# A change to a kernel

A Trainium2 kernel in Tile for eight cores. Each change is traced through the code before it is run; then its result is given, and at the end why.

## The inputs

From the reference program:

~~~python
kernel_name = 'mk_flamingo_gated_d1_seqx_r4_0d0f90'
~~~

The reference program's inputs, by name, type and shape, before any split over the cores:

~~~text
x: bfloat16 [32, 256, 256]
ctx_1024: bfloat16 [32, 256, 256]
g_xattn: bfloat16 [1]
g_ffn: bfloat16 [1]
L0_xattn_igate_w: bfloat16 [8, 768]
L0_xattn_igate_b: bfloat16 [8]
L0_xattn_fgate_w: bfloat16 [8, 768]
L0_xattn_fgate_b: bfloat16 [8]
L0_xattn_ln_scale: bfloat16 [256]
L0_ffn_W_fc: bfloat16 [1024, 256]
L0_ffn_W_proj: bfloat16 [256, 1024]
~~~

## The kernel

This version passes the check below.

~~~python
import math
import numpy as np
import concourse.bass as bass
import concourse.tile as tile
from concourse import mybir
from concourse.masks import make_identity
from concourse.libnrt import (
    PhysicalAddress,
    get_dma_mask_from_physical,
    logical_to_physical_core_id,
)
AF = mybir.ActivationFunctionType
ALU = mybir.AluOpType
F32 = mybir.dt.float32
BF16 = mybir.dt.bfloat16
PSUM = bass.MemoryType.PSUM
NB = 4
NH = 8
D = 256
S = 256
P = 128
FF = 1024
STEPS = 5
LIF_POOL = 2
EPSN = math.sqrt(32.0) * 1e-6
def input_shard_spec():
    return {
        "x": (("core_a", "core_b", "hbm"), None, None),
        "ctx_1024": (("core_a", "core_b", "hbm"), None, None),
    }
def _lif_thresholds():
    f = np.float32
    def count(y):
        mem = f(0)
        c = 0
        for _ in range(STEPS):
            r = f(1) if mem - f(1) > 0 else f(0)
            mem = f(f(0.9) * mem) + f(y) - r
            c += 1 if mem - f(1) > 0 else 0
        return c
    th = []
    for i in range(1, STEPS + 1):
        lo, hi = 0.0, 4.0
        for _ in range(60):
            mid = 0.5 * (lo + hi)
            if count(f(mid)) >= i:
                hi = mid
            else:
                lo = mid
        th.append(lo)
    return th
def kernel(tc, ins, outs):
    nc = tc.nc
    V, A, G, T, SP = nc.vector, nc.scalar, nc.gpsimd, nc.tensor, nc.sync
    x, ctx = ins["x"], ins["ctx_1024"]
    wi, wf = ins["L0_xattn_igate_w"], ins["L0_xattn_fgate_w"]
    bi, bfg = ins["L0_xattn_igate_b"], ins["L0_xattn_fgate_b"]
    lns, wfc, wpj = ins["L0_xattn_ln_scale"], ins["L0_ffn_W_fc"], ins["L0_ffn_W_proj"]
    gx, gf = ins["g_xattn"], ins["g_ffn"]
    out = outs[0]
    th = _lif_thresholds()
    from contextlib import ExitStack
    ET = mybir.EngineType
    with ExitStack() as es:
        cst = es.enter_context(tc.tile_pool(name="cst", bufs=1))
        wk = es.enter_context(tc.tile_pool(name="wk", bufs=2))
        psA = es.enter_context(tc.tile_pool(name="psA", bufs=2, space=PSUM))
        psF = es.enter_context(tc.tile_pool(name="psF", bufs=2, space=PSUM))
        psV = es.enter_context(tc.tile_pool(name="psV", bufs=1, space=PSUM))
        psY = es.enter_context(tc.tile_pool(name="psY", bufs=1, space=PSUM))
        mine = cst.tile([P, NB, 2, D], BF16, name="mine")
        recv = cst.tile([P, NB, 7, 2, D], BF16, name="recv")
        tcc = es.enter_context(tc.collective(replica_groups=[list(range(8))], shared_outs=[recv[:]], sems=NB + 1))
        def deliver(k, b, i0, i1):
            rows = slice(P * i0, P * i1)
            for arm in tc.SwitchCoreId([ET.Pool, ET.SP], n=256):
                rank = arm.logical % 8
                if rank:
                    root = logical_to_physical_core_id(arm.logical - rank, arm.node_id_4, trn_type="TRN2")
                    pa = PhysicalAddress.from_phys(root)
                    mask = get_dma_mask_from_physical(arm.pa.phys, root)
                    tcc.remote_dma(recv[:, b, rank - 1, i0:i1], mine[:, b, i0:i1], remote_sem=tcc.sems[k], pid=pa.pnc,
                                   routing_id=pa.rid, dma_engine_mask=mask)
                else:
                    total = 0
                    for r in range(1, 8):
                        p = logical_to_physical_core_id(arm.logical + r, arm.node_id_4, trn_type="TRN2")
                        total += bin(get_dma_mask_from_physical(p, arm.pa.phys)).count("1")
                    SP.dma_start(out=out[b, rows].rearrange("(i p) d -> p i d", p=P), in_=mine[:, b, i0:i1])
                    if k == 0:
                        tcc.wait_entry_barrier(synchronizes=[recv[:]])
                    tcc.wait_inc(tcc.sems[k], total, acquire=[recv[:, b, :, i0:i1]])
                    for r in range(1, 8):
                        SP.dma_start(out=out[NB * r + b, rows].rearrange("(i p) d -> p i d", p=P), in_=recv[:, b, r - 1, i0:i1])
        A.preload_act_table_set("natural_log_exp_and_others")
        xs = cst.tile([P, NB, 2, D], BF16, name="xs")
        cx = cst.tile([P, NB, 2, D], BF16, name="cx")
        wst = cst.tile([16, 769], BF16, name="wst")
        gst = cst.tile([P, 2], BF16, name="gst")
        lnst = cst.tile([P, D], BF16, name="lnst")
        wfs = cst.tile([P, 8, D], BF16, name="wfs")
        wps = cst.tile([P, 2, FF], BF16, name="wps")
        for b in range(NB):
            SP.dma_start(out=xs[:, b], in_=x[b].rearrange("(i p) d -> p i d", p=P))
            A.dma_start(out=cx[:, b], in_=ctx[b].rearrange("(i p) d -> p i d", p=P))
        SP.dma_start(out=wst[0:8, 0:768], in_=wi[:, :])
        SP.dma_start(out=wst[8:16, 0:768], in_=wf[:, :])
        SP.dma_start(out=wst[0:8, 768:769], in_=bi[:].unsqueeze(1))
        SP.dma_start(out=wst[8:16, 768:769], in_=bfg[:].unsqueeze(1))
        SP.dma_start(out=gst[:, 0:1], in_=gx[:].unsqueeze(0).to_broadcast([P, 1]))
        SP.dma_start(out=gst[:, 1:2], in_=gf[:].unsqueeze(0).to_broadcast([P, 1]))
        SP.dma_start(out=lnst[:], in_=lns[:].unsqueeze(0).to_broadcast([P, D]))
        SP.dma_start(out=wfs[:], in_=wfc[:, :].rearrange("(c p) d -> p c d", p=P))
        SP.dma_start(out=wps[:], in_=wpj[:, :].rearrange("(c p) f -> p c f", p=P))
        idb = cst.tile([P, P], BF16, name="idb")
        make_identity(nc, idb[:])
        eps5 = cst.tile([P, 1], F32, name="eps5")
        V.memset(eps5[:], 1e-5)
        ln32 = cst.tile([P, 1], F32, name="ln32")
        V.memset(ln32[:], 0.5 * math.log(32.0))
        zz = cst.tile([P, 256], BF16, name="zz")
        V.memset(zz[:], 0.0)
        wT = cst.tile([P, 4, 2, 32], BF16, name="wT")
        V.memset(wT[:], 0.0)
        va = cst.tile([P, NB, 2, NH, 33], BF16, name="va")
        V.memset(va[:, :, :, :, 32:33], 1.0)
        pm = cst.tile([P, 4, P], BF16, name="pm")
        V.memset(pm[:], 0.0)
        MT = cst.tile([P, 4, P], BF16, name="MT")
        V.memset(MT[:], 0.0)
        sel = cst.tile([16, 2, P], BF16, name="sel")
        G.memset(sel[:], 0.0)
        selv = sel[:].rearrange("p g (b z) -> p g b z", b=4)[:, :, :, 0:8]
        G.affine_select(selv, selv, pattern=[[-8, 2], [0, 4], [-1, 8]], compare_op=ALU.not_equal, fill=1.0, base=0, channel_multiplier=1)
        xn = cst.tile([P, NB, 2, D], BF16, name="xn")
        mv1 = cst.tile([P, 8, 2], F32, name="mv1")
        rs1 = cst.tile([P, 8], F32, name="rs1")
        def xnorm(e, b, i):
            j = 2 * b + i
            e.tensor_scalar(xn[:, b, i], xs[:, b, i], mv1[:, j, 0:1], rs1[:, j : j + 1], op0=ALU.subtract, op1=ALU.mult)
        def const_a():
            for k in range(4):
                v = pm[:, k].rearrange("p (r b h k) -> p r b h k", r=4, b=4, h=2)[:, :, :, :, k]
                G.affine_select(v, v, pattern=[[-1, 4], [-32, 4], [-4, 2]], compare_op=ALU.not_equal,
                                fill=(-1.0 if k == 0 else 1.0), base=0, channel_multiplier=1)
        m4 = cst.tile([P, 4, 8], F32, name="m4")
        c4 = cst.tile([P, 32], F32, name="c4")
        def const_b():
            G.memset(m4[:], 1.0)
            G.affine_select(m4[:], m4[:], pattern=[[-32, 4], [-4, 8]], compare_op=ALU.is_ge, fill=0.0, base=0, channel_multiplier=1)
            G.affine_select(m4[:], m4[:], pattern=[[32, 4], [4, 8]], compare_op=ALU.is_ge, fill=0.0, base=3, channel_multiplier=-1)
            G.memset(c4[:], 0.0)
            G.affine_select(c4[:], c4[:], pattern=[[-4, 32]], compare_op=ALU.not_equal, fill=1.0, base=0, channel_multiplier=1)
        I4 = cst.tile([P, 32], BF16, name="I4")
        def const_c():
            for r in range(4):
                rg = slice(32 * r, 32 * r + 32)
                G.affine_select(MT[rg], MT[rg], pattern=[[32, 4], [-1, P]], compare_op=ALU.is_ge, fill=-1e30, base=0, channel_multiplier=1)
        def vcopy(b, i):
            G.tensor_copy(va[:, b, i, :, 0:32], cx[:, b, i].rearrange("p (h e) -> p h e", h=NH))
        const_a()
        idf = cst.tile([P, P], F32, name="idf")
        make_identity(nc, idf[:])
        const_b()
        mk = cst.tile([P, 8], F32, name="mk")
        c0 = cst.tile([P, 2], F32, name="c0")
        bia = cst.tile([P, 2], F32, name="bia")
        tg = cst.tile([P, 2], F32, name="tg")
        kap = cst.tile([P, 1], F32, name="kap")
        sv = cst.tile([P, D], F32, name="sv")
        wcm = cst.tile([16, 512], BF16, name="wcm")
        xnT = cst.tile([P, 2, NB, S], BF16, name="xnT")
        cT = cst.tile([P, 2, NB, S], BF16, name="cT")
        st1 = cst.tile([P, 8, 6], F32, name="st1")
        L = cst.tile([P, 256], BF16, name="L")
        Rb = cst.tile([P, 256], BF16, name="Rb")
        R = cst.tile([P, NB, 2, 256], BF16, name="R")
        em = cst.tile([P, 2, NB, NH], F32, name="em")
        wfT = cst.tile([P, 2, FF], BF16, name="wfT")
        wpT = cst.tile([P, 8, D], BF16, name="wpT")
        def stats(b):
            for i in range(2):
                V.bn_stats(st1[:, 2 * b + i], xs[:, b, i])
            for i in range(2):
                V.bn_aggr(mv1[:, 2 * b + i], st1[:, 2 * b + i])
            A.activation(rs1[:, 2 * b : 2 * b + 2], mv1[:, 2 * b : 2 * b + 2, 1], AF.Ln, bias=eps5[:])
            A.activation(rs1[:, 2 * b : 2 * b + 2], rs1[:, 2 * b : 2 * b + 2], AF.Exp, scale=-0.5)
        def tposes(src, dst, b, eng):
            pt = psF.tile([P, 2, S], BF16, name="pt", tag="f")
            for i in range(2):
                for c in range(2):
                    T.transpose(pt[:, c, 128 * i : 128 * i + 128], src[:, b, i, 128 * c : 128 * c + 128], idb[:])
            if eng is A:
                A.copy(dst[:, :, b], pt[:])
            else:
                V.tensor_copy(dst[:, :, b], pt[:])
        pg = [None]
        def gates(b, cs_):
            for c in cs_:
                src = xnT if c < 2 else cT
                for g in range(2):
                    for bb in b:
                        T.matmul(pg[0][32 * bb : 32 * bb + 32, g, 0:256], wT[:, c, g], src[:, c % 2, bb], start=(c == 2), stop=(c == 1),
                                 tile_position=(0, 32 * bb))
        jk = psY.tile([P, 512], F32, name="jk", tag="y")
        def junk(n):
            for _ in range(n):
                T.matmul(jk[:, 0:256], zz[:, 0:128], zz[:], start=True, stop=True)
        def ffn_w(k):
            pt = psF.tile([P, 8, 128], BF16, name="pt", tag="f")
            c = k % 2
            for f in range(8):
                T.transpose(pt[:, f], wfs[:, f, 128 * c : 128 * c + 128] if k < 2 else wps[:, c, 128 * f : 128 * f + 128], idb[:])
            if k < 2:
                A.copy(wfT[:, c], pt[:].rearrange("p f q -> p (f q)"))
            else:
                A.copy(wpT[:, :, 128 * c : 128 * c + 128], pt[:])
        with tc.manual_schedule(engines={ET.PE, ET.Activation, ET.DVE, ET.Pool}):
            junk(15)
            stats(0)
            tposes(cx, cT, 0, A)
            junk(2)
            stats(1)
            tposes(cx, cT, 1, A)
            junk(2)
            xnorm(V, 0, 0)
            xnorm(V, 0, 1)
            stats(2)
            tposes(xn, xnT, 0, A)
            junk(2)
            V.tensor_copy(wcm[:, 0:256], wst[:, 0:256])
            V.tensor_tensor(wcm[:, 256:512], wst[:, 256:512], wst[:, 512:768], ALU.add)
            xnorm(V, 1, 0)
            xnorm(V, 1, 1)
            tposes(cx, cT, 2, A)
            pw = psV.tile([P, 4, 16], BF16, name="pw", tag="v")
            for c in range(4):
                T.transpose(pw[:, c], wcm[:, 128 * c : 128 * c + 128], idb[0:16, 0:16])
            junk(2)
            stats(3)
            tposes(xn, xnT, 1, A)
            V.tensor_copy(wT[:, :, :, 0:8], pw[:].rearrange("p c (g h) -> p c g h", g=2))
            junk(2)
            tposes(cx, cT, 3, A)
            xnorm(V, 2, 0)
            xnorm(V, 2, 1)
            xnorm(V, 3, 0)
            xnorm(V, 3, 1)
            pg[0] = psA.tile([P, 2, 512], F32, name="pg", tag="att")
            gates(range(4), (2, 3))
            tposes(xn, xnT, 2, A)
            junk(2)
            gates(range(3), (0, 1))
            tposes(xn, xnT, 3, V)
            pb = psV.tile([P, 2], F32, name="pb", tag="v")
            for g in range(2):
                T.matmul(pb[:, g : g + 1], sel[:, g], wst[:, 768:769], start=True, stop=True)
            junk(3)
            gates((3,), (0, 1))
            V.tensor_copy(bia[:], pb[:])
            V.tensor_reduce(mk[:], m4[:].rearrange("p q j -> p j q"), axis=mybir.AxisListType.X, op=ALU.add)
            V.tensor_reduce(c0[:, 0:1], c4[:], axis=mybir.AxisListType.X, op=ALU.add)
            V.tensor_scalar(c0[:, 1:2], c0[:, 0:1], -1.0, 1.0, op0=ALU.mult, op1=ALU.add)
            for r in range(4):
                rg = slice(32 * r, 32 * r + 32)
                G.tensor_copy(I4[rg], idb[rg, 32 * r : 32 * r + 32])
            for i in range(2):
                vcopy(0, i)
            const_c()
            for b in range(1, NB):
                for i in range(2):
                    vcopy(b, i)
            zi, zf = pg[0][:, 0, 0:256], pg[0][:, 1, 0:256]
            mz = wk.tile([P, 256], F32, name="mz", bufs=1)
            ab = wk.tile([P, 256], F32, name="ab", bufs=1)
            cs = wk.tile([P, 256], F32, name="cs", bufs=1)
            a = wk.tile([P, 256], F32, name="a", bufs=1)
            m = wk.tile([P, 256], BF16, name="m", bufs=1)
            hi = wk.tile([P, 3, 256], BF16, name="hi", bufs=1)
            ffn_w(0)
            junk(4)
            A.activation(ab[:], zf, AF.Abs, bias=bia[:, 1:2])
            A.activation(ab[:], ab[:], AF.Exp, scale=-1.0)
            V.tensor_scalar(mz[:], zf, bia[:, 1:2], 0.0, op0=ALU.add, op1=ALU.min)
            A.activation(ab[:], ab[:], AF.Ln, bias=1.0)
            V.tensor_tensor_scan(cs[:], mz[:], ab[:], 0.0, op0=ALU.add, op1=ALU.subtract)
            ffn_w(1)
            junk(6)
            V.scalar_tensor_tensor(a[:], zi, bia[:, 0:1], cs[:], op0=ALU.add, op1=ALU.subtract)
            V.tensor_tensor_scan(m[:], a[:], a[:], -3.0e38, op0=ALU.max, op1=ALU.max)
            A.copy(hi[:, 0], a[:])
            pp = psA.tile([P, 2, 512], F32, name="pp", tag="att")
            T.matmul(pp[:, 1, 0:256], pm[:, 0], m[:], start=True, stop=True)
            V.tensor_tensor(a[:], a[:], hi[:, 0], ALU.subtract)
            V.tensor_copy(hi[:, 1], a[:])
            V.tensor_tensor(hi[:, 2], a[:], hi[:, 1], ALU.subtract)
            A.activation(Rb[:], pp[:, 1, 0:256], AF.Identity, bias=c0[:, 1:2])
            for k in range(3):
                T.matmul(pp[:, 0, 0:256], pm[:, k + 1], hi[:, k], start=(k == 0), stop=(k == 2))
            for hh in range(2):
                V.tensor_scalar(R[:, 0, hh], Rb[:], mk[:, hh : hh + 1], None, op0=ALU.mult)
            A.activation(L[:], pp[:, 0, 0:256], AF.Identity, bias=c0[:, 0:1])
            A.activation(tg[:], gst[:], AF.Exp, scale=-2.0)
            V.tensor_scalar(tg[:], tg[:], 1.0, None, op0=ALU.add)
            V.reciprocal(tg[:], tg[:])
            V.tensor_scalar(tg[:], tg[:], 2.0, -1.0, op0=ALU.mult, op1=ALU.add)
            V.tensor_scalar(kap[:], tg[:, 1:2], 1.0 / STEPS, None, op0=ALU.mult)
            V.tensor_scalar(sv[:], lnst[:], tg[:, 0:1], None, op0=ALU.mult)
            for b in range(1, NB):
                for hh in range(2):
                    G.tensor_scalar(R[:, b, hh], Rb[:], mk[:, 2 * b + hh : 2 * b + hh + 1], None, op0=ALU.mult)
        def em_ops():
            V.tensor_tensor(cs[:], cs[:], m[:], ALU.add)
            pe = psY.tile([P, 2, 128], F32, name="pe", tag="y")
            for i in range(2):
                T.transpose(pe[:, i], cs[:, 128 * i : 128 * i + 128], idf[:])
            A.activation(em[:], pe[:].rearrange("p i (b z) -> p i b z", b=NB)[:, :, :, 0:8], AF.Exp, scale=-1.0, bias=ln32[:])
            V.tensor_scalar(em[:], em[:], EPSN, None, op0=ALU.add)
        HS = []
        last = {}
        for u in range(2 * NB):
            for half in range(2):
                for ti in range(u % 2 + 1):
                    HS.append((u, half, ti))
            last[u] = len(HS) - 1
        NS = len(HS)
        at_, dm_, C_ = {}, {}, {}
        U = [dict() for _ in range(2 * NB)]
        def qke(n):
            u, half, ti = HS[n]
            b, si = u // 2, u % 2
            at = psA.tile([P, 2, 512], F32, name="at", tag="att")
            at_[n] = at
            sl, tl = slice(128 * si, 128 * si + 128), slice(128 * ti, 128 * ti + 128)
            rgs = [slice(32 * r, 32 * r + 32) for r in (2 * half, 2 * half + 1)]
            for rr, rg in enumerate(rgs):
                T.matmul(at[:, rr, 0:256], L[rg, tl], R[rg, b, :, sl], start=True, stop=(ti != si))
            if ti == si:
                for z in range(4):
                    for rr, rg in enumerate(rgs):
                        ev = at[:, rr, 0:256].rearrange("p (h z j) -> p h z j", h=2, z=4)
                        T.matmul(ev[:, :, z], MT[rg, z], I4[rg].unsqueeze(1).to_broadcast([32, 2, 32]), start=False, stop=(z == 3))
            for hh in range(2):
                for rr, rg in enumerate(rgs):
                    T.matmul(at[:, rr, 256 + 128 * hh : 384 + 128 * hh], cT[rg, hh, b, tl], xnT[rg, hh, b, sl], start=True, stop=True)
        def expo(n):
            dm_[n] = wk.tile([P, 2, 256], BF16, name="dm", bufs=3)
            A.activation(dm_[n][:], at_[n][:, :, 0:256], AF.Exp)
        def cmul(n):
            C_[n] = wk.tile([P, 2, 256], BF16, name="C", bufs=5)
            V.tensor_tensor(C_[n][:], at_[n][:, :, 256:512], dm_[n][:], ALU.mult)
        def pvmm(n):
            u, half, ti = HS[n]
            b, si = u // 2, u % 2
            if ti != si:
                return
            if half == 0:
                U[u]["pv"] = psV.tile([P, NH, 33], F32, name="pv", tag="v")
            for rr in range(2):
                for hh in range(2):
                    h = 2 * half + rr + 4 * hh
                    for t in range(si + 1):
                        C = C_[n - si + t]
                        T.matmul(U[u]["pv"][:, h], C[:, rr, 128 * hh : 128 * hh + 128], va[:, b, t, h], start=(t == 0), stop=(t == si))
        def ln_a(u):
            d = U[u]
            pv, b, si = d["pv"], u // 2, u % 2
            nrm = wk.tile([P, NH], F32, name="nrm")
            A.activation(nrm[:], pv[:, :, 32], AF.Abs)
            V.scalar_tensor_tensor(nrm[:], nrm[:], EPSN, em[:, si, b], op0=ALU.add, op1=ALU.max)
            V.reciprocal(nrm[:], nrm[:])
            d["hv"] = wk.tile([P, D], F32, name="hv")
            d["s"] = wk.tile([P, 8], F32, name="s", bufs=6)
            V.scalar_tensor_tensor(d["hv"][:].rearrange("p (h e) -> p h e", h=NH), pv[:, :, 0:32], 1.0,
                                   nrm[:].unsqueeze(2).to_broadcast([P, NH, 32]), op0=ALU.mult, op1=ALU.mult, accum_out=d["s"][:, 0:1])
            V.tensor_scalar(d["s"][:, 1:2], d["s"][:, 0:1], -1.0 / D, None, op0=ALU.mult)
            sq = wk.tile([P, D], F32, name="sq")
            A.activation(sq[:], d["hv"][:], AF.Square, bias=d["s"][:, 1:2], accum_out=d["s"][:, 2:3])
        def ln_b(u):
            d = U[u]
            s_, hv, b, si = d["s"], d["hv"], u // 2, u % 2
            V.scalar_tensor_tensor(hv[:], hv[:], s_[:, 1:2], sv[:], op0=ALU.add, op1=ALU.mult)
            A.activation(s_[:, 2:3], s_[:, 2:3], AF.Ln, scale=1.0 / D, bias=eps5[:])
            A.activation(s_[:, 2:3], s_[:, 2:3], AF.Exp, scale=-0.5)
            d["x1"] = wk.tile([P, D], F32, name="x1", bufs=5)
            V.scalar_tensor_tensor(d["x1"][:], hv[:], s_[:, 2:3], xs[:, b, si], op0=ALU.mult, op1=ALU.add, accum_out=s_[:, 3:4])
            V.tensor_scalar(s_[:, 4:5], s_[:, 3:4], -1.0 / D, None, op0=ALU.mult)
        def ln_c(u):
            d = U[u]
            s_ = d["s"]
            d["xc"] = wk.tile([P, D], BF16, name="xc")
            (V if u >= 2 * NB - 2 else G).tensor_scalar(d["xc"][:], d["x1"][:], s_[:, 4:5], None, op0=ALU.add)
            sq = wk.tile([P, D], F32, name="sq")
            A.activation(sq[:], d["x1"][:], AF.Square, bias=s_[:, 4:5], accum_out=s_[:, 5:6])
        def ri_(u):
            s_ = U[u]["s"]
            V.tensor_scalar(s_[:, 5:6], s_[:, 5:6], 1.0 / D, 1e-5, op0=ALU.mult, op1=ALU.add)
            V.reciprocal(s_[:, 6:7], s_[:, 5:6])
        def tp(u):
            d = U[u]
            d["xcT"] = wk.tile([P, 2, P], BF16, name="xcT")
            pt = psF.tile([P, 2, P], BF16, name="ptx", tag="f")
            for c in range(2):
                T.transpose(pt[:, c], d["xc"][:, 128 * c : 128 * c + 128], idb[:])
            A.copy(d["xcT"][:], pt[:])
            d["h2"] = wk.tile([P, 8, P], BF16, name="h2")
        def f1(u, q):
            d = U[u]
            pf = psF.tile([P, 4, P], F32, name="pf", tag="f")
            for fo in range(4):
                f = 4 * q + fo
                for c in range(2):
                    T.matmul(pf[:, fo], wfT[:, c, 128 * f : 128 * f + 128], d["xcT"][:, c], start=(c == 0), stop=(c == 1))
            d["hr", q] = wk.tile([P, 4, P], BF16, name="hr", bufs=3)
            A.activation(d["hr", q][:], pf[:], AF.Relu)
        def f1s(u, q):
            d = U[u]
            hr = d["hr", q]
            e = G if q == 0 and u < 2 * NB - 2 else V
            e.tensor_tensor(d["h2"][:, 4 * q : 4 * q + 4], hr[:], hr[:], ALU.mult)
        def ymm(u, q):
            d = U[u]
            if q == 0:
                d["py"] = psY.tile([P, D], F32, name="py", tag="y")
            for f in range(4 * q, 4 * q + 4):
                T.matmul(d["py"][:], d["h2"][:, f], wpT[:, f], start=(f == 0), stop=(f == 7))
            if q == 1:
                d["ys"] = wk.tile([P, D], F32, name="ys")
                A.activation(d["ys"][:], d["py"][:], AF.Copy, scale=d["s"][:, 6:7])
        def lif(u):
            d = U[u]
            d["sp"] = wk.tile([P, STEPS, D], BF16, name="sp")
            for k in range(STEPS):
                e = G if k < LIF_POOL and u < 2 * NB - 2 else V
                e.tensor_scalar(d["sp"][:, k], d["ys"][:], th[k], None, op0=ALU.is_gt)
        def lif2(u):
            d = U[u]
            b, si = u // 2, u % 2
            pc = psF.tile([P, D], F32, name="pc", tag="f")
            for i, k in enumerate([*range(LIF_POOL, STEPS), *range(LIF_POOL)]):
                T.matmul(pc[:], idb[:], d["sp"][:, k], start=(i == 0), stop=(i == STEPS - 1))
            V.scalar_tensor_tensor(mine[:, b, si], pc[:], kap[:], d["x1"][:], op0=ALU.mult, op1=ALU.add)
        early = [(lif2, 8), (ri_, 4), (ln_b, 2)]
        late = [(tp, 4), (lambda u: f1(u, 0), 4), (ln_a, 1), (ln_c, 3), (lambda u: f1s(u, 0), 5), (lambda u: f1(u, 1), 5),
                (lambda u: ymm(u, 0), 6), (lambda u: f1s(u, 1), 6), (lambda u: ymm(u, 1), 7), (lif, 7)]
        end = NS + 9
        for n in range(-1, end):
            with tc.manual_schedule(engines={ET.PE}):
                if n + 1 < NS:
                    qke(n + 1)
                if 0 <= n < NS:
                    expo(n)
                if 0 <= n - 1 < NS:
                    pvmm(n - 1)
                for f, off in early:
                    for u in range(2 * NB):
                        if last[u] + off == n:
                            f(u)
                if 0 <= n < NS:
                    cmul(n)
                if n == 0:
                    em_ops()
                if n in (0, 1):
                    ffn_w(2 + n)
                for f, off in late:
                    for u in range(2 * NB):
                        if last[u] + off == n:
                            f(u)
            for u in range(2 * NB):
                if last[u] + 8 == n:
                    if u == 2 * NB - 1:
                        deliver(NB, NB - 1, 1, 2)
                    elif u == 2 * NB - 2:
                        deliver(NB - 1, NB - 1, 0, 1)
                    elif u % 2:
                        deliver(u // 2, u // 2, 0, 2)
~~~

## The check

Each version is built for the chip and then run in the instruction-level simulator with its race detector on. The run must end, and the outputs must be finite and agree with the reference within bounds. A version can fail by a data race, a semaphore race, a deadlock, NaN or inf, wrong values, a read of memory that it has not written, or a refusal by the build. The simulator fills memory that was never written with NaN and refuses most reads of bytes that still belong to an earlier tile. Tile gives a tile its slot at its first write; tiles of one tag take their slots in the order in which the code first writes them, while other ready work may be reordered; a deadlock over slots is found when the kernel is built.

## Change 1, to the kernel above

~~~diff
--- before.py
+++ after.py
@@ -168,7 +168,7 @@
         tg = cst.tile([P, 2], F32, name="tg")
         kap = cst.tile([P, 1], F32, name="kap")
         sv = cst.tile([P, D], F32, name="sv")
-        wcm = cst.tile([16, 512], BF16, name="wcm")
+        wcm = cst.tile([16, 256], BF16, name="wcm")
         xnT = cst.tile([P, 2, NB, S], BF16, name="xnT")
         cT = cst.tile([P, 2, NB, S], BF16, name="cT")
         st1 = cst.tile([P, 8, 6], F32, name="st1")
@@ -185,15 +185,18 @@
                 V.bn_aggr(mv1[:, 2 * b + i], st1[:, 2 * b + i])
             A.activation(rs1[:, 2 * b : 2 * b + 2], mv1[:, 2 * b : 2 * b + 2, 1], AF.Ln, bias=eps5[:])
             A.activation(rs1[:, 2 * b : 2 * b + 2], rs1[:, 2 * b : 2 * b + 2], AF.Exp, scale=-0.5)
-        def tposes(src, dst, b, eng):
-            pt = psF.tile([P, 2, S], BF16, name="pt", tag="f")
+        pt_ = {}
+        def tposes(src, dst, b):
+            if dst is cT:
+                pt = psF.tile([P, 2, S], BF16, name="pt", tag="f")
+            else:
+                pt = psA.tile([P, 2, S], BF16, name="ptn", tag="att")
             for i in range(2):
                 for c in range(2):
                     T.transpose(pt[:, c, 128 * i : 128 * i + 128], src[:, b, i, 128 * c : 128 * c + 128], idb[:])
-            if eng is A:
-                A.copy(dst[:, :, b], pt[:])
-            else:
-                V.tensor_copy(dst[:, :, b], pt[:])
+            pt_[dst is cT, b] = pt
+        def evac(dst, b, eng):
+            (A.copy if eng is A else V.tensor_copy)(dst[:, :, b], pt_[dst is cT, b][:])
         pg = [None]
         def gates(b, cs_):
             for c in cs_:
@@ -211,56 +214,62 @@
             c = k % 2
             for f in range(8):
                 T.transpose(pt[:, f], wfs[:, f, 128 * c : 128 * c + 128] if k < 2 else wps[:, c, 128 * f : 128 * f + 128], idb[:])
+            pt_["w", k] = pt
+        def ffn_e(k):
+            pt, c = pt_["w", k], k % 2
             if k < 2:
                 A.copy(wfT[:, c], pt[:].rearrange("p f q -> p (f q)"))
             else:
                 A.copy(wpT[:, :, 128 * c : 128 * c + 128], pt[:])
         with tc.manual_schedule(engines={ET.PE, ET.Activation, ET.DVE, ET.Pool}):
-            junk(15)
+            junk(11)
+            tposes(cx, cT, 0)
+            evac(cT, 0, A)
             stats(0)
-            tposes(cx, cT, 0, A)
             junk(2)
+            tposes(cx, cT, 1)
             stats(1)
-            tposes(cx, cT, 1, A)
-            junk(2)
             xnorm(V, 0, 0)
             xnorm(V, 0, 1)
+            xnorm(G, 1, 0)
+            evac(cT, 1, A)
             stats(2)
-            tposes(xn, xnT, 0, A)
+            junk(3)
+            tposes(xn, xnT, 0)
+            evac(xnT, 0, A)
+            xnorm(V, 1, 1)
+            tposes(cx, cT, 2)
+            G.tensor_tensor(wcm[:], wst[:, 256:512], wst[:, 512:768], ALU.add)
+            xnorm(G, 2, 0)
+            stats(3)
+            tposes(xn, xnT, 1)
+            evac(cT, 2, A)
+            evac(xnT, 1, A)
             junk(2)
-            V.tensor_copy(wcm[:, 0:256], wst[:, 0:256])
-            V.tensor_tensor(wcm[:, 256:512], wst[:, 256:512], wst[:, 512:768], ALU.add)
-            xnorm(V, 1, 0)
-            xnorm(V, 1, 1)
-            tposes(cx, cT, 2, A)
-            pw = psV.tile([P, 4, 16], BF16, name="pw", tag="v")
-            for c in range(4):
-                T.transpose(pw[:, c], wcm[:, 128 * c : 128 * c + 128], idb[0:16, 0:16])
-            junk(2)
-            stats(3)
-            tposes(xn, xnT, 1, A)
-            V.tensor_copy(wT[:, :, :, 0:8], pw[:].rearrange("p c (g h) -> p c g h", g=2))
-            junk(2)
-            tposes(cx, cT, 3, A)
-            xnorm(V, 2, 0)
             xnorm(V, 2, 1)
             xnorm(V, 3, 0)
             xnorm(V, 3, 1)
+            tposes(cx, cT, 3)
+            evac(cT, 3, A)
+            pw = psV.tile([P, 4, 16], BF16, name="pw", tag="v")
+            for c in range(4):
+                w = wst[:, 128 * c : 128 * c + 128] if c < 2 else wcm[:, 128 * c - 256 : 128 * c - 128]
+                T.transpose(pw[:, c], w, idb[0:16, 0:16])
+            V.tensor_copy(wT[:, :, :, 0:8], pw[:].rearrange("p c (g h) -> p c g h", g=2))
+            junk(2)
+            tposes(xn, xnT, 2)
+            evac(xnT, 2, A)
             pg[0] = psA.tile([P, 2, 512], F32, name="pg", tag="att")
+            junk(2)
             gates(range(4), (2, 3))
-            tposes(xn, xnT, 2, A)
-            junk(2)
+            tposes(xn, xnT, 3)
+            evac(xnT, 3, V)
             gates(range(3), (0, 1))
-            tposes(xn, xnT, 3, V)
             pb = psV.tile([P, 2], F32, name="pb", tag="v")
             for g in range(2):
                 T.matmul(pb[:, g : g + 1], sel[:, g], wst[:, 768:769], start=True, stop=True)
-            junk(3)
+            V.tensor_copy(bia[:], pb[:])
             gates((3,), (0, 1))
-            V.tensor_copy(bia[:], pb[:])
-            V.tensor_reduce(mk[:], m4[:].rearrange("p q j -> p j q"), axis=mybir.AxisListType.X, op=ALU.add)
-            V.tensor_reduce(c0[:, 0:1], c4[:], axis=mybir.AxisListType.X, op=ALU.add)
-            V.tensor_scalar(c0[:, 1:2], c0[:, 0:1], -1.0, 1.0, op0=ALU.mult, op1=ALU.add)
             for r in range(4):
                 rg = slice(32 * r, 32 * r + 32)
                 G.tensor_copy(I4[rg], idb[rg, 32 * r : 32 * r + 32])
@@ -278,19 +287,23 @@
             m = wk.tile([P, 256], BF16, name="m", bufs=1)
             hi = wk.tile([P, 3, 256], BF16, name="hi", bufs=1)
             ffn_w(0)
-            junk(4)
+            ffn_w(1)
+            junk(12)
             A.activation(ab[:], zf, AF.Abs, bias=bia[:, 1:2])
             A.activation(ab[:], ab[:], AF.Exp, scale=-1.0)
             V.tensor_scalar(mz[:], zf, bia[:, 1:2], 0.0, op0=ALU.add, op1=ALU.min)
+            V.tensor_reduce(mk[:], m4[:].rearrange("p q j -> p j q"), axis=mybir.AxisListType.X, op=ALU.add)
+            V.tensor_reduce(c0[:, 0:1], c4[:], axis=mybir.AxisListType.X, op=ALU.add)
+            V.tensor_scalar(c0[:, 1:2], c0[:, 0:1], -1.0, 1.0, op0=ALU.mult, op1=ALU.add)
             A.activation(ab[:], ab[:], AF.Ln, bias=1.0)
+            ffn_e(0)
             V.tensor_tensor_scan(cs[:], mz[:], ab[:], 0.0, op0=ALU.add, op1=ALU.subtract)
-            ffn_w(1)
-            junk(6)
             V.scalar_tensor_tensor(a[:], zi, bia[:, 0:1], cs[:], op0=ALU.add, op1=ALU.subtract)
             V.tensor_tensor_scan(m[:], a[:], a[:], -3.0e38, op0=ALU.max, op1=ALU.max)
             A.copy(hi[:, 0], a[:])
             pp = psA.tile([P, 2, 512], F32, name="pp", tag="att")
             T.matmul(pp[:, 1, 0:256], pm[:, 0], m[:], start=True, stop=True)
+            junk(6)
             V.tensor_tensor(a[:], a[:], hi[:, 0], ALU.subtract)
             V.tensor_copy(hi[:, 1], a[:])
             V.tensor_tensor(hi[:, 2], a[:], hi[:, 1], ALU.subtract)
@@ -300,6 +313,8 @@
             for hh in range(2):
                 V.tensor_scalar(R[:, 0, hh], Rb[:], mk[:, hh : hh + 1], None, op0=ALU.mult)
             A.activation(L[:], pp[:, 0, 0:256], AF.Identity, bias=c0[:, 0:1])
+            ffn_e(1)
+            V.tensor_tensor(cs[:], cs[:], m[:], ALU.add)
             A.activation(tg[:], gst[:], AF.Exp, scale=-2.0)
             V.tensor_scalar(tg[:], tg[:], 1.0, None, op0=ALU.add)
             V.reciprocal(tg[:], tg[:])
@@ -310,7 +325,6 @@
                 for hh in range(2):
                     G.tensor_scalar(R[:, b, hh], Rb[:], mk[:, 2 * b + hh : 2 * b + hh + 1], None, op0=ALU.mult)
         def em_ops():
-            V.tensor_tensor(cs[:], cs[:], m[:], ALU.add)
             pe = psY.tile([P, 2, 128], F32, name="pe", tag="y")
             for i in range(2):
                 T.transpose(pe[:, i], cs[:, 128 * i : 128 * i + 128], idf[:])
@@ -462,6 +476,9 @@
                     em_ops()
                 if n in (0, 1):
                     ffn_w(2 + n)
+                    ffn_e(2 + n)
+                if 0 <= n < 6:
+                    junk(4)
                 for f, off in late:
                     for u in range(2 * NB):
                         if last[u] + off == n:
~~~

### Trace

1. The hunks in order:
   - `wcm` shrinks from [16, 512] to [16, 256].
   - `tposes` loses its eviction. xn tiles now come from `psA` tag "att" and cx tiles stay in `psF` tag "f". `evac` and the dict `pt_` are new.
   - `ffn_w` is split into PE transposes and `ffn_e`.
   - The prologue is reordered. Some `xnorm` calls and the `wcm` add go to G, `pw` reads `wst` directly for c < 2, and the junk counts change.
   - `ffn_w(1)` and the `mk`/`c0` reductions move, and `V.tensor_tensor(cs[:], cs[:], m[:], ALU.add)` moves out of `em_ops`.
   - The main loop gains `ffn_e(2 + n)` and `if 0 <= n < 6: junk(4)`, which touches `jk` in `psY`, tag "y".

2. `wcm`: the only writer is `G.tensor_tensor(wcm[:], wst[:, 256:512], wst[:, 512:768], ALU.add)`, which writes columns 0:256. The readers are c = 2, slice 0:128, and c = 3, slice 128:256. For c = 0 and 1, `wst[:, 0:128]` and `wst[:, 128:256]` on 16 partitions are written by the two 8-row DMAs `wst[0:8, 0:768]` and `wst[8:16, 0:768]`. All operands are SBUF, so GpSimd may take them. Every byte has a writer, and the widths match the old 512 columns. Closed.

3. `xnorm(G, ...)` covers (1,0) and (2,0). It reads `xs`, `mv1` and `rs1`, all SBUF. (1,0) follows `stats(1)` and (2,0) follows `stats(2)`. Each of the 8 (b, i) pairs appears exactly once: V takes 00, 01, 11, 21, 30 and 31, and G takes 10 and 20. Does any `tposes(xn, ...)` come before its norm in the code? Batch 0 follows 00/01, batch 1 follows 10 and 11, batch 2 follows 20 and 21, and batch 3 follows 30 and 31. No.

4. PSUM space and "att" order. `psA` has 2 slots of [P, 2, 512] F32, 4096 bytes, so 4 banks. With `psF` 2, `psV` 1 and `psY` 1, that makes 8 banks. `ptn` is [P, 2, 256] BF16, 1024 bytes, and fits in an existing slot. First writes in order are xnT0, xnT1, xnT2, `pg`, xnT3, `pp`, `at`. xnT2 needs `evac(xnT, 0, A)`, `pg` needs `evac(xnT, 1, A)`, and xnT3 needs `evac(xnT, 2, A)`. `pp` takes the slot that `evac(xnT, 3, V)` frees while `pg` is still live. The last uses of `pg` are `zf` in `mz` and `zi` in `a`, before the first `at`. No wait here points forward in an engine's order.

5. "f" order: cT0, cT1, cT2, cT3, w0, w1. cT2 needs `evac(cT, 0, A)`, cT3 needs `evac(cT, 1, A)`, w0 needs `evac(cT, 2, A)` and w1 needs `evac(cT, 3, A)`, all coded earlier. `ffn_w(1)` is written before `ffn_e(0)`, but two slots hold both. `ffn_w(2)` at n = 0 needs w0 released by `ffn_e(0)`, and `ffn_w(3)` at n = 1 needs w1 released by `ffn_e(1)`. Both are in the prologue. The keys `pt_["w", k]` and `pt_[dst is cT, b]` are set before they are read. Closed.

6. Engine order in the prologue, checked for a cycle. Activation runs evac cT0, stats 0, stats 1, evac cT1, stats 2, evac xnT0, stats 3, evac cT2, evac xnT1, cT3, xnT2. DVE runs stats 0, stats 1, the norms of batch 0, stats 2, norm 11, stats 3, then the rest. xnT0 on PE needs norms 00/01, which need `rs1` from Activation's stats 0, already earlier. xnT1 needs norm (1,1) on V and (1,0) on G, each resting on `stats(1)`. No engine waits on something behind its own queue.

7. "v" order is `pw`, `pb`, `pv`. `pw` is read by the `wT` copy and `pb` by the `bia` copy, each before the next tile's first write. Closed.

8. `cs`: the add with `m` now comes after `V.scalar_tensor_tensor(a[:], zi, ..., cs[:], ...)`, the other reader, and before the transposes of `em_ops`. It happens once. The value is unchanged.

9. Tag "y", `bufs=1`, one slot. The tiles are `jk`, allocated as `psY.tile([P, 512], F32, name="jk", tag="y")` and first written by `junk(11)`; then `pe` in `em_ops` at n = 0; then each `py`. Before the change the last `junk` was `junk(6)` in the prologue, so `jk` had no accessor after it, and `pe` could take the slot. Now `if 0 <= n < 6: junk(4)` adds 24 matmuls into `jk[:, 0:256]`. Which comes first on PE, `pe` or these?

10. Trip n = 0, in code order: `qke(1)`, `expo(0)`, no `pvmm`, `cmul(0)`, `em_ops()`, `ffn_w(2)`, `ffn_e(2)`, `junk(4)`. The block is under `tc.manual_schedule(engines={ET.PE})`, so PE keeps this order. The transposes into `pe` come before `junk(4)`. The first write of `pe` needs the only "y" slot, which `jk` has held since the prologue.

11. When is `jk` released? A release depends on all accessors of the tile, and they run to `junk(4)` at n = 5. So the `pe` transposes wait for a release that follows PE matmuls of n = 0 to 5, and the matmuls of n = 0 stand behind those transposes on PE. That is a cycle.

12. Could `jk` and `pe` coexist, or could `junk` get a fresh tile? `jk = psY.tile(...)` is called once outside `junk`, so every call writes the same tile. `psY` has `bufs=1`, and `pe` names `tag="y"`. Could the junk calls be pulled ahead of `pe`? PE is under manual order inside the n = 0 block, so the `junk(4)` of n = 0 stays behind the transposes into `pe`, and that call alone keeps `jk` held. Neither way out is open.

13. The middle and last trips only confirm it. At n = 3 `junk(4)` still touches `jk`. `last[0]` is 1, so `ymm(0, 0)` falls at n = 7, after the last junk at n = 5; `py` alone would not clash. The clash is with `pe` at n = 0.

14. Would it appear instead as a write through a stale tile, or a race? `pe` cannot be given the slot while `jk` has accessors to come, so no overlapping access is ever issued. Slot waits that cannot be met are found at the build.

15. Weighing: the prologue, the new operands, the "att", "f" and "v" tags and the moved `cs` add all close. The "y" tag does not, on any schedule: `pe` waits for `jk`, and `jk` ends behind `pe` on PE. The forecast is a deadlock over the single `psY` slot, found when the kernel is built, before any value is computed.

Verdict before the run: it deadlocks (chance of passing: 3 in 100).

### Result

The version deadlocked.

~~~text
concourse.bass_interp.DeadlockException: Deadlock detected!
Tile pe_505 (needed by I-506, InstMatmult from kernel.py::330) is waiting for a slot of tag 'y' of pool 'psY' (bufs=1); all of that tag's slots are held by jk_212.
Tile pv_641 (needed by I-642, InstMatmult from kernel.py::378) is waiting for a slot of tag 'v' of pool 'psV' (bufs=1); all of that tag's slots are held by pv_536.
Tile at_791 (needed by I-792, InstMatmult from kernel.py::351) is waiting for a slot of tag 'att' of pool 'psA' (bufs=2); all of that tag's slots are held by at_708, at_760.
Tile C_780 (needed by I-781, InstTensorTensor from kernel.py::365) is waiting for a slot of tag 'C' (without tag= or offset=, a tile's tag is its name) of pool 'wk' (bufs=5); all of that tag's slots are held by C_581, C_615, C_650, C_682, C_733.
If the tiles on a line above must be live at the same time, raise bufs= for their tag or give some of them another tag.
Core 0, ins I-507, InstMatmult from kernel.py::330 deadlocked waiting for instruction I-506, InstMatmult from kernel.py::330 to start in instruction I-507
Core 0, ins I-508, InstActivation from kernel.py::331 deadlocked waiting for instruction I-507, InstMatmult from kernel.py::330 to complete in instruction I-508
Core 0, ins I-508, InstActivation from kernel.py::331 deadlocked waiting for instruction I-506, InstMatmult from kernel.py::330 to complete in instruction I-508
Core 0, ins I-509, InstTensorScalarPtr from kernel.py::332 deadlocked waiting for instruction I-508, InstActivation from kernel.py::331 to complete in instruction I-509
Core 0, ins I-511, InstMatmult from kernel.py::216 deadlocked waiting for instruction I-507, InstMatmult from kernel.py::330 to start in instruction I-511
Core 0, ins I-512, InstMatmult from kernel.py::216 deadlocked waiting for instruction I-511, InstMatmult from kernel.py::216 to start in instruction I-512
[cut]
~~~

## Trying a fix

Steps 9 to 11 found it: `pe_505`, needed by I-506, waits for tag 'y' of `psY` (bufs=1), held by `jk_212`; I-511, a junk matmul, waits behind `pe`'s I-507. `junk` must take its own tile per call, so each is released; PSUM has no spare bank.

~~~diff
--- before.py
+++ after.py
@@ -206,6 +206,6 @@
                         T.matmul(pg[0][32 * bb : 32 * bb + 32, g, 0:256], wT[:, c, g], src[:, c % 2, bb], start=(c == 2), stop=(c == 1),
                                  tile_position=(0, 32 * bb))
-        jk = psY.tile([P, 512], F32, name="jk", tag="y")
         def junk(n):
+            jk = psY.tile([P, 512], F32, name="jk", tag="y")
             for _ in range(n):
                 T.matmul(jk[:, 0:256], zz[:, 0:128], zz[:], start=True, stop=True)
~~~

The prologue's last junk tile ends before `pe`. The junk tile of n = 0 waits only for `em`'s activation, which needs nothing later on PE; those of n = 1 to 5 follow in turn, and the first `py` comes at n = 7. PSUM stays at 8 banks. The `pv`, `at` and `C` waits should clear once `em` exists. The remaining risk is a fault in the reordered prologue that the deadlock hid. Chance of passing: 90 in 100.

The patched version passed the check.

The run confirms that one `jk` tile per `junk` call ends the deadlock and that the rest of the change passes with it; the patched version was not run on a chip. The patch cures the fault, and its cost is a wait: `junk(4)` at n = 0, and with it the PE work behind it, waits for the activation reading `pe`. "I-511, a junk matmul" is false: line 216 is the `T.transpose` of `ffn_w`, here `ffn_w(2)`, ahead of `junk(4)` on PE.

## Why change 1 failed

The rule, from the language's tile pools and the message, is that tiles of one tag share the pool's slots, and that a slot is released only after all accessors of its tile. In the passing kernel the same single `jk` was safe because its last call, `junk(6)`, stood in the prologue, before `em_ops` first wrote `pe`.

On a chip. The build stops while the instructions are being ordered, so no program exists and nothing reaches a chip.

The trace in hindsight. The forecast of a deadlock was right. Steps 9 to 11 decided it and hold. Step 12 found the reason the repair works: `jk` is made once outside `junk`. The 24 matmuls of step 9 are 6 trips of 4. The pass of the patched version, which keeps the new prologue order and the `psA`, `psF` and `psV` tags, bears out that they close.

To carry over. When a change adds later uses of a tile, such as one allocated once outside a helper, check every other tile of that tag first written between its old last use and the new one, against `bufs` and against whatever holds the new uses behind that tile, be it the manual order of an engine or a dependency.
